# A change to a kernel

A Trainium2 kernel in raw Bass. Each change is traced through the code before it is run; then its result is given, and at the end why.

## The inputs

From the reference program:

~~~python
kernel_name = 'mk_flamingo_gated_d1_seqx_r4_28e059'
~~~

The reference program's inputs, by name, type and shape:

~~~text
x: float32 [16, 256, 512]
ctx_2048: float32 [16, 256, 512]
g_xattn: float32 [1]
g_ffn: float32 [1]
L0_xattn_time_decay: float32 [512]
L0_xattn_time_first: float32 [512]
L0_ffn_router: float32 [512, 8]
L0_ffn_w_up_gate: float32 [8, 512, 704]
L0_ffn_w_down: float32 [8, 352, 512]
L0_ffn_shared_w_up_gate: float32 [512, 2816]
L0_ffn_shared_w_down: float32 [1408, 512]
~~~

## The kernel

This version passes the check below. Parts that the changes do not touch are left out, as marked.

~~~python
from collections import namedtuple
from contextlib import ExitStack
import concourse.bass as bass
from concourse import mybir
F32, F16, U32 = mybir.dt.float32, mybir.dt.float16, mybir.dt.uint32
ALU, ACT, AX = mybir.AluOpType, mybir.ActivationFunctionType, mybir.AxisListType
P = 128
BATCH, STEPS, D = 16, 256, 512
KT = D // P
TILES = BATCH * STEPS // P
UNITS = BATCH
UT = STEPS // P
UN = UT * P
GT = 4
GROUPS = TILES // GT
NTOK = TILES * P
SEG = P + 1
E, TOPK, I, J = 8, 2, 352, 1408
CAP = -(-(NTOK * TOPK * 5) // (E * 4))
ET = CAP // P
CH = 256
EC = CAP // CH
IT = -(-I // P)
IM = [min(P, I - P * m) for m in range(IT)]
JT = J // P
EPS = 1e-5
WS = 2.0 ** 7
HS = 2.0 ** 4
TRASH = E * CAP
WCH = 2 * KT + IT
NPOS = NTOK * TOPK // P + E - 1
START = [max(0, NPOS - ET * (E - e)) for e in range(E)]
# ... lines 33 to 38 stand in the diff
EARLY_LOAD_AT = {((v, m + 1) if m + 1 < JT else (v + 1, 0)): q + 2 for q, (v, m) in enumerate(EARLY_SLOTS) if q + 2 < WCH}
SMALL = 9728
TABS = 6
PSTEPS = 8
PMADE = 10
CMADE = 6 + 6 + 4 + E - 1
HELD = 3
FIRST_HELD = UNITS - HELD
HTILES = HELD * UT
# ... lines 48 to 73 left out
class Unit(namedtuple("Unit", "n i")):
    @property
    def v(self):
        return 2 * self.n + self.i
    @property
    def par(self):
        return self.i % 2
    @property
    def half(self):
        return self.n + self.i // 2
    @property
    def fixed(self):
        return isinstance(self.n, int)
    def shift(self, d):
        return Unit(self.n, self.i + d)
    def exists(self):
# ... lines 90 to 96 stand in the diff
    @property
# ... lines 98 to 105 stand in the diff
def key(u, s):
    return (u.v, s) if u.fixed else None
def build(nc, x, ctx_in, g_x, g_f, t_decay, t_first, router, w_ug, w_dn, s_ug, s_dn, out):
    es = ExitStack()
    with es:
# ... lines 111 to 114 left out
        def sem(name):
            return es.enter_context(nc.semaphore(name))
        xhl_d = nc.dram_tensor("xhl_d", (NTOK, 2 * D), F16, kind="Internal").ap()
        moe_d = nc.dram_tensor("moe_d", (NTOK + 4 * P, D), F32, kind="Internal").ap()
        slot_d = nc.dram_tensor("slot_d", (TRASH + TOPK * NTOK, 2), F32, kind="Internal").ap()
# ... lines 120 to 136 left out
        at = [0]
# ... lines 138 to 152 left out
        UW = 2 * 2 * KT * I
        EW = UW + IT * 2 * D
# ... lines 155 to 157 left out
        at[0] = 0
# ... lines 159 to 170 left out
        fr = [HOMES * EW // 2]
        def freed(words):
            a = acc[:, fr[0]:fr[0] + words]
            fr[0] += words
            return a
# ... lines 176 to 179 left out
        wst = [acc[:, 2 * EW // 2 + D * r:2 * EW // 2 + D * (r + 1)] for r in range(2)]
        assert 2 * EW // 2 + 2 * D <= SMALL
        fr[0] = SMALL
        def small(words, rows=E * ET):
# ... lines 184 to 188 left out
        places = small(NPOS)
# ... lines 190 to 192 left out
        home_row = small(HOMES * HOMES * ET, 1)
        no_home = home_row[:, ET - 1:ET - 1 + NPOS]
        landed = small(NPOS + 1, 1)
        spare_rows = small(NPOS + 1, 1)
        spare = small(NPOS, 1)
        spare_at = small(NPOS, 1)
        lane = small(P, 1)
        ones = small(P, 1)
        begins = small(NPOS * E, 1).rearrange("p (t e) -> p t e", e=E)
        begin = small(NPOS, 1)
        filled = small(E * ET).rearrange("p (e j) -> p e j", e=E)
        counts = small(1 + 2 * E)
        parts = small(2 * E).rearrange("p (a e) -> p a e", a=2)
        own = small(2)
# ... lines 207 to 212 stand in the diff
        tab_rows = srng[0:2 * KT, 1, 0:P]
        prefw = srng[:, 0, 0:2 * P].rearrange("p (m r) -> p m r", m=2)
        ident = sb("ident", [P, P], F32)
        pref = sb("pref", [P, 2, P], F16)
        iotae = sb("iotae", [P, E], F32)
        rowid = sb("rowid", [P, TILES], F32)
# ... lines 219 to 233 left out
        sidx = sb("sidx", [P, 2 * GT], U32)
        stw = sb("stw", [P, TOPK, GT, 2], F32)
        wexp = sb("wexp", [P, 2, GT], F32)
# ... lines 237 to 251 left out
        PL = pb("PL", [P, 512])
        sp_waits = sem("sp_waits"); dve_waits = sem("dve_waits"); pool_waits = sem("pool_waits"); act_waits = sem("act_waits")
        tab_in = sem("tab_in"); tab_turned = sem("tab_turned")
        const_in = sem("const_in"); pmade = sem("pmade"); tabs = sem("tabs")
        exps = sem("exps"); consts = sem("consts"); rhi = sem("rhi"); rlo = sem("rlo")
        x_in = [[sem(f"x_in{p}{k}") for k in range(UT)] for p in range(2)]; v_in = [sem(f"v_in{r}") for r in range(2)]
        bn_done = [sem(f"bn{n}") for n in range(2)]; inv_done = [sem(f"inv{n}") for n in range(2)]
        k_norm = sem("k_norm"); k_turned = sem("k_turned"); v_turned = sem("v_turned"); v_used = sem("v_used")
        ek_ready = sem("ek_ready"); k2_ready = sem("k2_ready")
        d_used = sem("d_used"); scanned_d = sem("scanned_d"); summed_d = sem("summed_d"); nd_ready = sem("nd_ready")
        carried = sem("carried"); scanned = sem("scanned"); summed = sem("summed")
        rcp_done = sem("rcp_done"); y_done = sem("y_done"); y_turned = sem("y_turned"); x2_done = sem("x2_done")
        xln_ready = sem("xln_ready"); xhi_ready = sem("xhi_ready"); xlo_ready = sem("xlo_ready")
        xhl_stored = [sem(f"xhl_stored{r}") for r in range(2)]
        x_turned = [sem(f"x_turned{r}") for r in range(2)]
        logits_ready = sem("logits_ready"); logits_taken = sem("logits_taken"); top_steps = sem("top_steps")
        wu_in = [sem(f"wu_in{r}") for r in range(JT)]
        wd_in = [sem(f"wd_in{r}") for r in range(JT)]
        wu_sc = sem("wu_sc"); wu_hi = sem("wu_hi"); wu_lo = sem("wu_lo"); wu_lo0 = sem("wu_lo0")
        wd_sc = sem("wd_sc"); wd_hi = sem("wd_hi"); wd_lo = sem("wd_lo")
        up_ready = sem("up_ready"); silu_done = sem("silu_done"); h_ready = sem("h_ready")
        hhi_ready = sem("hhi_ready"); hlo_ready = sem("hlo_ready")
        down_ready = sem("down_ready"); down_added = sem("down_added")
        rsteps = sem("rsteps"); pos_ready = sem("pos_ready"); diff_ready = sem("diff_ready"); wexp_ready = sem("wexp_ready")
        tr_steps = sem("tr_steps")
        slots_zeroed = sem("slots_zeroed"); zeros_made = sem("zeros_made"); slots_sent = sem("slots_sent")
        slots_back = sem("slots_back"); slots_turned = sem("slots_turned"); gidx_ready = sem("gidx_ready")
        cmade = sem("cmade"); counts_ready = sem("counts_ready"); psteps = sem("psteps")
        homes_turned = sem("homes_turned"); homes_ready = sem("homes_ready"); drains_ready = sem("drains_ready")
# ... lines 281 to 296 stand in the diff
        eh_turned = sem("eh_turned"); edown_ready = sem("edown_ready"); ostaged = sem("ostaged")
        rows_added = [sem(f"rows_added{r}") for r in range(2)]; moe_started = sem("moe_started")
        sums_in = sem("sums_in")
        combined = sem("combined"); out_stored = sem("out_stored")
        def acc_tile(c):
            return acc[:, bass.ds(c * D, D)]
# ... lines 303 to 310 left out
        MOE_PARTS = FIRST_HELD + 1
# ... lines 312 to 321 left out
        def _(sp):
            def wait_alone(s, v):
                sp.wait_ge(s, v)
                sp.sem_inc(sp_waits, 1)
            def load_x(u, k):
                c = u.tile(k)
                sp.dma_start(acc_tile(c), x_rows[bass.ds(c * P, P), :]).then_inc(x_in[u.par][k], 16)
            def load_ctx(c, r):
                sp.dma_start(ctxb[r], ctx_rows[bass.ds(c * P, P), :]).then_inc(v_in[r], 16)
            def load_u(m):
                for g in range(2):
                    sp.dma_start(ust[m][:, g], ug_v[:, g, m]).then_inc(wu_in[m], 16)
            def load_d(j):
                sp.dma_start(dst[j], dn_v[:, j]).then_inc(wd_in[j], 16)
            def turn_and_store(u, k):
                c = u.tile(k)
                wait_alone(xlo_ready, c + 1)
                if not (u.fixed and u.v < 2):
                    wait_alone(up_ready, JT * (u.v - 1))
                sp.dma_start_transpose(
                    xT[:, u.par, :, :, k * P:(k + 1) * P].rearrange("p h k t -> p (h k) t"), x16[k]).then_inc(x_turned[k], 16)
                sp.dma_start(xhl_d[bass.ds(c * P, P), :], x16[k]).then_inc(xhl_stored[k], 16)
            def start_sums(u):
                wait_alone(down_added, UT * u.v + UT)
                sp.dma_start(moe_d[bass.ds(u.v * UN, UN), :].rearrange("(j p) d -> p j d", p=P),
                             acc[:, bass.ds(u.v * UT * D, UT * D)].rearrange("p (j d) -> p j d", j=UT)).then_inc(moe_started, 16)
# ... lines 348 to 355 stand in the diff
                    k, g = q // 2, q % 2
                    sp.dma_start(wst[r][:, 0:I], w_ug[e, k * P:(k + 1) * P, g * I:(g + 1) * I]).then_inc(ew_in[r], 16)
                else:
                    j = q - 2 * KT
                    sp.dma_start(wst[r][0:IM[j], :], w_dn[e, j * P:j * P + IM[j], :]).then_inc(ew_in[r], 16)
            def unit(u, first=0):
                for s in range(first, JT):
                    if s == 1 and not (u.fixed and not 2 <= u.v < FIRST_HELD + 2):
                        start_sums(u.shift(-2))
                    for v, k in tiles_at("turn_v", u, s):
                        if v.shift(1).exists():
                            wait_alone(v_turned, v.tile(k) + 1)
                            load_ctx(v.tile(k) + 2, k)
                    for m in W_LOAD_AT.get(key(u, s), ()):
                        load_u(m)
                    for v, k in tiles_at("split_x", u, s):
                        turn_and_store(v, k)
                        if v.shift(2).exists():
                            if u.fixed and u.v in (1, 2):
                                sp.wait_ge(wd_lo, 5 if u.v == 1 and k == 0 else 6 if u.v == 1 else JT)
                                sp.wait_ge(wu_lo0, 1)
                                sp.wait_ge(wu_lo, JT - 1)
                            load_x(v.shift(2), k)
                    if key(u, s) in EARLY_LOAD_AT:
                        load_chunk(0, EARLY_LOAD_AT[key(u, s)])
                    for j in D_LOAD_AT.get(key(u, s), ()):
                        load_d(j)
                    if key(u, s) == (0, 7):
                        sp.wait_ge(pmade, PMADE)
                        sp.dma_start(moe_d[NTOK - HTILES * P:NTOK + 4 * P, :].rearrange("(p a) (b c) -> p (a b) c", p=P, c=P),
                                     zeros[:, :].unsqueeze(1).to_broadcast([P, (HTILES + 4) * KT, P])).then_inc(moe_started, 16)
# ... lines 387 to 395 left out
            for v in range(-1, 2):
                unit(Unit(0, v))
            with sp.Fori(*LOOP) as n:
                for i in range(2):
                    unit(Unit(n, i))
            for v in range(2 * LOOP[1], UNITS - 1):
                if v == EARLY_SLOTS[0][0]:
                    sp.wait_ge(moe_started, 16 * EARLY_PARTS)
                    for q in range(2):
                        load_chunk(0, q)
                unit(Unit(0, v))
            def turn_slots(t):
                sp.wait_ge(gathered[t % 4], 16 * (t // 4 + 1))
# ... lines 409 to 419 stand in the diff
            for t in range(NPOS):
                if t + 4 < NPOS:
                    turn_slots(t + 4)
                for e, q in chunks_at(t + LOAD_AHEAD):
                    load_chunk(e, q)
            for r in range(2):
                sp.wait_ge(rows_added[r], 16 * ((NPOS + 1 - r) // 2))
            held = FIRST_HELD * UN
            sp.dma_start(sums, moe_d[held:NTOK, :].rearrange("(j p) d -> p j d", p=P)).then_inc(sums_in, 16)
            for lo in range(0, held, held // 2):
                sp.dma_start(out_rows[lo:lo + held // 2, :].rearrange("(p a) d -> p (a d)", p=P),
                             moe_d[lo:lo + held // 2, :].rearrange("(p a) d -> p (a d)", p=P)).then_inc(out_stored, 16)
            for c in range(FIRST_HELD * UT, TILES):
                sp.wait_ge(combined, HTILES)
                sp.wait_ge(down_added, c + 1)
                sp.dma_start(out_rows[c * P:(c + 1) * P, :], acc[:, c * D:(c + 1) * D]).then_inc(out_stored, 16)
            sp.wait_ge(out_stored, 16 * (2 + HTILES))
            sp.wait_ge(moe_started, 16 * MOE_PARTS)
            for r in range(2):
                sp.wait_ge(xhl_stored[r], 16 * UNITS)
            sp.wait_ge(slots_sent, 16 * TOPK * TILES)
        @block.gpsimd
        def _(pool):
# ... lines 443 to 466 left out
            pool.dma_start(slot_d[0:E * CAP, :].rearrange("(a b) o -> a b o", b=2 * P), zslot).then_inc(slots_zeroed, 16)
            def wait_alone(s, v):
                pool.wait_ge(s, v)
                pool.sem_inc(pool_waits, 1)
            def inv_std(n, c):
# ... lines 472 to 478 left out
                pool.tensor_scalar(nmr[:, n:n + 1], mv[:, n, 0:1], rstd[:, n:n + 1], -1.0, ALU.mult,
                                   ALU.mult).then_inc(inv_done[n], 1)
            def factors(c):
# ... lines 482 to 492 left out
                pool.tensor_tensor(nd_of(c)[:, 1], ekv, e12[:, 1, :].unsqueeze(2).to_broadcast([P, KT, P]),
                                   ALU.mult).then_inc(k2_ready, 1)
# ... lines 495 to 499 left out
                pool.wait_ge(scanned, c + 1)
                pool.tensor_tensor(nd_of(c)[:, 0], nd_of(c)[:, 0], scan_out[:, 0, :, 0:P], ALU.add).then_inc(summed, 1)
            def send_slots(r, t):
                if t == 0:
# ... lines 504 to 511 stand in the diff
            def split_down_lo(m):
                pool.wait_ge(wd_hi, m + 1)
                pool.tensor_tensor(sD[:, m, 1], dst[m], sD[:, m, 0], ALU.subtract).then_inc(wd_lo, 1)
            def hidden_lo(u, m):
# ... lines 516 to 518 left out
                pool.tensor_tensor(hh[:, u.par, m, 1, :], srng[:, r, :], hh[:, u.par, m, 0, :], ALU.subtract).then_inc(hlo_ready, 1)
            def unit(u, first=0):
                for s in range(first, JT):
                    if not (u.fixed and u.v < 0):
                        w = u if s >= 2 else u.shift(-1)
                        if w.exists():
                            hidden_lo(w, (s - 2) % JT)
                    for v, k in tiles_at("factors", u, s):
                        factors(v.tile(k))
                    for v, k in tiles_at("den", u, s):
                        add_den(v.tile(k))
                    for v, k in tiles_at("num", u, s):
                        add_num(v.tile(k))
                    for v, k in tiles_at("add_y", u, s):
                        inv_std(1, v.tile(k))
                    if key(u, s) == (13, 4):
                        expert_tables()
                    if key(u, s) == (13, 5):
                        place_tables()
                    if key(u, s) == (13, 7):
                        home_tables()
                    for v, k in tiles_at("stats_x", u, s):
                        inv_std(0, v.tile(k))
                    for m in UP_LO_AT.get(key(u, s), ()):
                        split_up_lo(m)
                    for m in DN_LO_AT.get(key(u, s), ()):
                        split_down_lo(m)
                    if u.par == 0 and s > 7 and not (u.fixed and (u.v < 2 or u.v == UNITS - 2)):
                        for t in ((0,), (1,), (2, 3))[s - 8]:
                            send_slots(group_route(u.half - 1), t)
                    if u.fixed and u.v == UNITS - 3 and s == 10:
                        send_slots(group_route(u.half), 0)
                    if u.fixed and u.v == UNITS - 2 and s in (0, 2, 4):
                        send_slots(group_route(u.half - 1), 1 + s // 2)
# ... lines 553 to 576 left out
            def home_tables():
# ... lines 578 to 582 left out
                for e in range(E - 2, -1, -1):
                    keep(pool.affine_select(out=home_of, in_=home_of, compare_op=ALU.is_ge, fill=float(e % HOMES),
                                            base=-ET * (e + 1), pattern=[[0, 1]], channel_multiplier=1))
# ... lines 586 to 627 left out
            def gather_rows(t):
                if t >= 4:
                    pool.wait_ge(xg_turned[t % 4], 16 * (t // 4))
                pool.indirect_dma_start(
                    out=xg[t % 4], out_offset=None, in_=xhl_d,
                    in_offset=bass.IndirectOffsetOnAxis(ap=gidx[:, t:t + 1], axis=0)).then_inc(gathered[t % 4], 16)
# ... lines 634 to 652 left out
        def _(act):
# ... lines 654 to 663 left out
            def wait_alone(s, v):
                act.wait_ge(s, v)
                act.sem_inc(act_waits, 1)
# ... lines 667 to 730 left out
            def unit(u, first=0, also=None):
                for s in range(first, JT):
                    for v, k in tiles_at("norm_x2", u, s):
                        norm_x2(v, k)
                    for v, k in tiles_at("norm_k", u, s):
                        norm_k(v.tile(k))
                    for v, k in tiles_at("turn_k", u, s):
                        exp_k(v.tile(k))
                    if u.fixed and u.v >= UNITS - 2:
                        if s == (6 if u.v == UNITS - 2 else 1):
                            exp_diff(LAST[u.par])
                    elif u.par == 1 and s == 8 and not (u.fixed and u.v < 0):
                        exp_diff(group_route(u.half))
                    for m in UP_HI_AT.get(key(u, s), ()):
                        split_up_hi(m)
                    for m in DN_HI_AT.get(key(u, s), ()):
                        split_down_hi(m)
                    if not (u.fixed and u.v < 0):
                        if s > 0:
                            hidden_hi(u, s - 1, buf_of(u))
                        elif not (u.fixed and u.v == 0):
                            hidden_hi(u.shift(-1), JT - 1, u.shift(-1).par)
                        hidden_silu(u, s)
                        if also is not None:
                            also(s)
            def weights_hi(e, q):
                r, n = chunk_home(WCH * e + q)
                act.wait_ge(ew_in[r], n)
                if q < 2 * KT:
                    act.activation(eU[e % HOMES][:, q % 2, 0, q // 2], wst[r][:, 0:I], ACT.Copy, scale=WS).then_inc(ew_hi, 1)
                else:
                    j = q - 2 * KT
                    act.activation(eD[e % HOMES][0:IM[j], j, 0], wst[r][0:IM[j], :], ACT.Copy, scale=WS).then_inc(ew_hi, 1)
# ... lines 764 to 766 left out
            def prologue():
# ... lines 768 to 779 left out
                norm_x2(Unit(0, 0), 0)
                split_up_hi(5)
                norm_k(3)
                norm_x2(Unit(0, 0), 1)
# ... lines 784 to 786 left out
            for v in range(2):
                unit(Unit(0, v))
            with act.Fori(*LOOP) as n:
                for i in range(2):
# ... lines 791 to 797 stand in the diff
                if t >= 2:
                    act.wait_ge(eh_turned, t - 1)
                act.activation(eh[:, t % 2, 0:I], up_set[t % 2][0][:, 0:I], ACT.Silu, scale=1.0 / WS).then_inc(esilu_done, 1)
            def expert_hi(t):
# ... lines 802 to 819 left out
        def _(pe):
# ... lines 821 to 848 left out
            def logits(u, k):
                c = u.tile(k)
                pe.wait_ge(x_turned[k], 16 * (u.v + 1))
                if isinstance(c, int) and c == 0:
                    pe.wait_ge(rlo, 1)
                else:
                    pe.wait_ge(logits_taken, c)
                if k == 1 and u.fixed and u.v == UNITS - 1:
                    pe.wait_ge(rsteps, LAST[0].base + LAST[0].pre + 1)
                elif k == 1 and u.par == 0 and not (u.fixed and u.v == 0):
                    r = group_route(u.half - 1)
                    pe.wait_ge(rsteps, r.base + r.pre + 1)
                for hl in range(2):
                    for kt in range(KT):
                        mm = pe.matmul(PL[:, 0:2 * E], xT[:, u.par, hl, kt, k * P:(k + 1) * P], rt_w[:, :, kt, :],
                                       start=(hl == 0 and kt == 0), stop=(hl == 1 and kt == KT - 1))
                mm.then_inc(logits_ready, 1)
            def positions(r, taken):
                pe.wait_ge(rsteps, r.base + r.pre)
                pe.wait_ge(logits_taken, taken)
                pe.matmul(PL[:, 0:r.nt * E], pref[:, 0, :], ohs[:, 0:r.nt, :], start=True, stop=False)
                pe.matmul(PL[:, 0:r.nt * E], pref[:, 1, :], ohx[:, 0:r.nt, :], start=False, stop=True).then_inc(pos_ready, 1)
            def up_pair(u, m, attend, attend_late):
# ... lines 872 to 889 left out
                            mm = pe.matmul(PU[r][:, gu * UN:(gu + 1) * UN], sU[:, m, gu, a, kt, :], xT[:, u.par, b, kt, :],
                                           start=(kt == 0 and a + b == 0), stop=(kt == KT - 1 and a == 1))
                            done += 1
                mm.then_inc(up_ready, 1)
# ... lines 894 to 900 stand in the diff
                pe.matmul(PR[:, NPOS:2 * NPOS], tokt[:, :, 1], Pm, start=True, stop=True).then_inc(slots_turned, 1)
            def count_all():
                r = LAST[1]
                pe.wait_ge(rsteps, r.base + r.pre + 2)
                pe.matmul(PL[0:E * ET, 0:E], pref[:, 1, 0:E * ET], ohx[:, 0, :], start=True, stop=True).then_inc(counts_ready, 1)
            def place_homes():
                pe.wait_ge(psteps, PSTEPS)
                pe.matmul(PL[0:1, E:E + NPOS], home_of, Pm, start=True, stop=True).then_inc(homes_turned, 1)
                pe.matmul(PL[0:1, E + NPOS:E + 2 * NPOS], one, Pm, start=True, stop=True).then_inc(homes_turned, 1)
            def down_block(u, j):
                if u.fixed and u.v == 0:
                    pe.wait_ge(wd_lo, j + 1)
                elif j == 0:
                    pe.wait_ge(down_added, UT * u.v)
                pe.wait_ge(hlo_ready, JT * u.v + j + 1)
                for t in range(UT):
# ... lines 917 to 921 left out
            def unit(u, first=0):
                for s in range(first, JT):
                    for v, k in tiles_at("turn_k", u, s):
                        turn_k(v, k)
                    def attend():
# ... lines 927 to 946 stand in the diff
                        down_block(u.shift(-1), s - 1)
                        if s == JT - 1:
                            down_block(u.shift(-1), s)
            pe.wait_ge(pmade, PMADE)
            pe.wait_ge(tab_in, 32)
            pe.transpose(PR[:, 0:2 * KT], tab_rows, ident[0:2 * KT, 0:2 * KT]).then_inc(tab_turned, 1)
            def prologue():
                first, second = Unit(0, 0), Unit(0, 1)
                for k in range(UT):
# ... lines 956 to 976 left out
            def expert_up(t, h, between):
                for e in range(E):
                    if START[e] == t:
                        pe.wait_ge(ew_lo, WCH * (e + 1))
# ... lines 981 to 1045 left out
        def _(dve):
            def wait_alone(s, v):
                dve.wait_ge(s, v)
                dve.sem_inc(dve_waits, 1)
# ... lines 1050 to 1121 left out
            def choose_experts(c):
                dve.wait_ge(logits_ready, c + 1)
                dve.tensor_reduce(lt[:, :], PL[:, 0:2 * E].rearrange("p (n e) -> p e n", n=2), AX.X, ALU.add).then_inc(logits_taken, 1)
                wait_alone(logits_taken, c + 1)
                dve.max(top8[:, :], lt[:, :]).then_inc(top_steps, 1)
                wait_alone(top_steps, 4 * c + 1)
                dve.max_index(top8i[:, :], top8[:, :], lt[:, :]).then_inc(top_steps, 1)
                dve.wait_ge(top_steps, 4 * c + 2)
                dve.tensor_copy(topv[:, bass.ds(2 * c, 2)], top8[:, 0:2]).then_inc(top_steps, 1)
                dve.tensor_copy(topi[:, bass.ds(2 * c, 2)], top8i[:, 0:2]).then_inc(top_steps, 1)
            def split_first_lo():
                dve.wait_ge(wu_hi, 1)
                dve.tensor_tensor(sU[:, 0, :, 1], ust[0], sU[:, 0, :, 0], ALU.subtract).then_inc(wu_lo0, 1)
            def hidden(u, m):
# ... lines 1136 to 1138 left out
                dve.scalar_tensor_tensor(out=srng[:, r, :], in0=PU[r][:, UN:2 * UN], scalar=HS / WS, in1=srng[:, r, :],
                                         op0=ALU.mult, op1=ALU.mult).then_inc(h_ready, 1)
            def hidden_lo(u, m, buf):
# ... lines 1142 to 1145 left out
                dve.tensor_tensor(hh[:, buf, m, 1, :], srng[:, r, :], hh[:, buf, m, 0, :], ALU.subtract).then_inc(hlo_ready, 1)
            def slot_indices():
                dve.wait_ge(slots_turned, 2)
                dve.wait_ge(moe_started, 16 * MOE_PARTS)
                dve.memset(eh[:, :, I:IT * P], 0.0)
                dve.tensor_scalar(gidx[:, :], PR[:, 0:NPOS], NTOK + 0.25, NTOK - 0.75, ALU.add, ALU.min).then_inc(gidx_ready, 1)
                dve.tensor_scalar(didx[:, :], PR[:, 0:NPOS], NTOK + 0.25, None, ALU.add).then_inc(gidx_ready, 1)
                dve.tensor_scalar(wslot[:, :], PR[:, NPOS:2 * NPOS], gates[:, 0:1], None, ALU.mult).then_inc(gidx_ready, 1)
            def pstep(n, ins):
                ins.then_inc(psteps, 1)
                wait_alone(psteps, n)
            def place_tiles():
# ... lines 1158 to 1160 left out
                pstep(1, dve.tensor_tensor(filled, PL[0:E * ET, 0:E].unsqueeze(2).to_broadcast([E * ET, E, ET]),
                                           multiples.unsqueeze(1).to_broadcast([E * ET, E, ET]), ALU.is_gt))
                pstep(2, dve.tensor_reduce(counts[:, 1:1 + E], filled, AX.X, ALU.add))
                pstep(3, dve.tensor_tensor_scan(counts[:, 1 + E:1 + 2 * E], counts[:, 0:E], earliest, 0.0, ALU.add, ALU.max))
                flat = parts.rearrange("p a e -> p (a e)")
                pstep(4, dve.tensor_tensor(flat, counts[:, 1:1 + 2 * E], own_tile, ALU.add))
                pstep(5, dve.tensor_tensor(parts, parts, sel.unsqueeze(1).to_broadcast([E * ET, 2, E]), ALU.mult))
                pstep(6, dve.tensor_reduce(own, parts, AX.X, ALU.add))
                pstep(7, dve.scalar_tensor_tensor(out=place, in0=own[:, 0:1], scalar=0.0, in1=own[:, 1:2],
# ... lines 1170 to 1185 stand in the diff
                dve.wait_ge(down_ready, c + 1)
                dve.scalar_tensor_tensor(out=acc_tile(c), in0=PX[t][:, :], scalar=gates[:, 0:1], in1=acc_tile(c),
                                         op0=ALU.mult, op1=ALU.add).then_inc(down_added, 1)
            def step(r, n, ins):
                ins.then_inc(rsteps, 1)
                wait_alone(rsteps, r.base + n)
            def tstep(r, n, ins):
                ins.then_inc(tr_steps, 1)
                wait_alone(tr_steps, 10 * r.i + n)
            def chosen(t, r):
                return t[:, bass.ds(2 * r.c0, 2 * r.nt)].rearrange("p (t n) -> p n t", n=2)
            def route_choices(r):
                wait_alone(top_steps, 4 * (r.c0 + r.nt))
                vg, tg, nt = chosen(topv, r), chosen(topi, r), r.nt
                dve.tensor_tensor(wexp[:, 0, 0:nt], vg[:, 1], vg[:, 0], ALU.subtract).then_inc(diff_ready, 1)
# ... lines 1201 to 1204 left out
                for t in range(1, nt):
                    dve.tensor_tensor(ohx[:, t], ohx[:, t - 1], ohs[:, t - 1], ALU.add).then_inc(rsteps, 1)
                    dve.wait_ge(rsteps, r.base + 3 + t)
            def take_positions(r):
                nt, pre = r.nt, r.pre
                wait_alone(pos_ready, r.i + 1)
                step(r, pre + 1, dve.tensor_copy(pos[:, 0:nt, :], PL[:, 0:nt * E].rearrange("p (t e) -> p t e", e=E)))
                step(r, pre + 2, dve.tensor_tensor(ohx[:, 0], ohx[:, nt - 1], ohs[:, nt - 1], ALU.add))
            def count_slots(r):
                nt, pre = r.nt, r.pre
                for k in range(TOPK):
                    step(r, pre + 3 + k, dve.tensor_tensor(sprod[:, k, 0:nt], oh[:, k, 0:nt], pos[:, 0:nt, :], ALU.mult))
                step(r, pre + 5, dve.tensor_reduce(posk[:, :, 0:nt], sprod[:, :, 0:nt, :], AX.X, ALU.add))
                step(r, pre + 6, dve.tensor_scalar(valid[:, :, 0:nt], posk[:, :, 0:nt], float(CAP), None, ALU.is_lt))
# ... lines 1219 to 1240 stand in the diff
                address_slots(r)
            def unit(u, first=0, also=None):
                for s in range(first, JT):
                    if not (u.fixed and u.v < 0):
                        w = u if s > 0 else u.shift(-1)
# ... lines 1246 to 1249 left out
                    if s == 0 and not (u.fixed and not 2 <= u.v < FIRST_HELD + 2):
                        for t in range(UT):
                            add_down(UT * (u.v - 2) + t, t, PD)
                    for v, k in tiles_at("add_y", u, s):
                        add_y(v.tile(k))
                    for v, k in tiles_at("choose", u, s):
                        if k == 1 and not (u.fixed and u.v == UNITS - 1):
                            choose_experts(v.tile(k))
                    if u.fixed and u.v == UNITS - 1 and s == 0:
                        choose_experts(TILES - 1)
# ... lines 1260 to 1263 left out
                    for v, k in tiles_at("divide", u, s):
                        divide(v.tile(k))
                    for v, k in tiles_at("den", u, s):
                        den(v, k)
# ... lines 1268 to 1286 stand in the diff
                        if s == 9:
                            take_positions(group_route(u.half))
                            if u.fixed and u.v == UNITS - 3:
                                count_slots(group_route(u.half))
                                address_slots(group_route(u.half))
                    elif not (u.fixed and u.v < 2):
# ... lines 1293 to 1327 left out
            def weights_lo(e, q):
                w = WCH * e + q
                r = chunk_home(w)[0]
                dve.wait_ge(ew_hi, w + 1)
                if q < 2 * KT:
                    hi, lo = (eU[e % HOMES][:, q % 2, a, q // 2] for a in range(2))
                    dve.scalar_tensor_tensor(out=lo, in0=wst[r][:, 0:I], scalar=WS, in1=hi,
                                             op0=ALU.mult, op1=ALU.subtract).then_inc(ew_lo, 1)
                else:
                    j = q - 2 * KT
                    hi, lo = (eD[e % HOMES][0:IM[j], j, a] for a in range(2))
                    dve.scalar_tensor_tensor(out=lo, in0=wst[r][0:IM[j], :], scalar=WS, in1=hi,
                                             op0=ALU.mult, op1=ALU.subtract).then_inc(ew_lo, 1)
            def early_lo(v, m):
                if (v, m) in EARLY_AT:
# ... lines 1343 to 1351 stand in the diff
            def expert_hidden(t):
                dve.wait_ge(esilu_done, t + 1)
                dve.scalar_tensor_tensor(out=eh[:, t % 2, 0:I], in0=up_set[t % 2][1][:, 0:I], scalar=HS / WS,
                                         in1=eh[:, t % 2, 0:I], op0=ALU.mult, op1=ALU.mult).then_inc(eh_ready, 1)
            def expert_lo(t):
                dve.wait_ge(ehhi_ready, t + 1)
                dve.tensor_tensor(ehT[:, t % 2, 1, :], PR[:, 0:IT * P], ehT[:, t % 2, 0, :], ALU.subtract).then_inc(ehlo_ready, 1)
            for t in range(NPOS + 1):
                if t == 2:
                    add_down(FIRST_HELD * UT, 0, (PT, PR))
# ... lines 1362 to 1367 left out
            wait_alone(down_added, FIRST_HELD * UT + 2)
# ... lines 1369 to 1390 left out
~~~

## The check

Each version is built for the chip and then run in the instruction-level simulator with its race detector on. The run must end, and the outputs must be finite and agree with the reference within bounds. A version can fail by a data race, a semaphore race, a deadlock, NaN or inf, wrong values, a read of memory that it has not written, or a refusal by the build. The simulator fills memory that was never written with NaN and refuses most reads of bytes that still belong to an earlier tile.

## Change 1, to the kernel above

~~~diff
--- before.py
+++ after.py
@@ -33,6 +33,9 @@
 HOMES = 3
 STAGED = 8
 LOAD_AHEAD = 4
+SECOND = 5
+TABLE_AT = 9
+SECOND_AT = {2: [0], 3: [1, 2], 4: [3], 5: [4], 6: [5, 6], 7: [7], 8: [8, 9], 9: [10]}
 EARLY = 2
 EARLY_SLOTS = [(v, m) for v in (12, 13, 14) for m in (0, 5, 7, 10)][:WCH]
 EARLY_AT = {slot: q for q, slot in enumerate(EARLY_SLOTS)}
@@ -90,7 +93,7 @@
         return not self.fixed or 0 <= self.v < UNITS
     def tile(self, k):
         return UT * self.v + k
-class Route(namedtuple("Route", "i base c0 nt")):
+class Route(namedtuple("Route", "i base c0 nt at")):
     @property
     def pre(self):
         return self.nt + 2
@@ -98,8 +101,8 @@
     def end(self):
         return self.base + self.pre + 8
 def group_route(g):
-    return Route(g, 14 * g, GT * g, GT)
-LAST = [Route(GROUPS - 1, 14 * (GROUPS - 1), TILES - GT, UT), Route(GROUPS, 14 * (GROUPS - 1) + 12, TILES - UT, UT)]
+    return Route(g, 14 * g, GT * g, GT, 0)
+LAST = [Route(GROUPS - 1, 14 * (GROUPS - 1), TILES - GT, UT, 0), Route(GROUPS, 14 * (GROUPS - 1) + 12, TILES - UT, UT, UT)]
 def tiles_at(stage, u, s):
     return [(u.shift(-(o // JT)), k) for k, o in enumerate(STAGE_AT[stage])
             if o % JT == s and u.shift(-(o // JT)).exists()]
@@ -207,6 +210,8 @@
         place = small(1)
         Pm = small(NPOS)
         assert fr[0] <= HOMES * EW // 2
+        wst += wst + [freed(D) for _ in range(SECOND - 2)]
+        assert fr[0] <= HOMES * EW // 2
         sUw = wreg[:, 0:JT * 2048].bitcast(F32)
         wst += [sUw[:, D * r:D * (r + 1)] for r in range(STAGED)]
         sums = sUw[:, STAGED * D:(STAGED + HTILES) * D].rearrange("p (j c) -> p j c", j=HTILES)
@@ -281,16 +286,19 @@
         gathered = [sem(f"gathered{r}") for r in range(4)]
         xg_turned = [sem(f"xg_turned{r}") for r in range(4)]
         def chunk_home(w):
+            if w < WCH:
+                return w % 2, 16 * (w // 2 + 1)
             if w < EARLY * WCH:
-                return w % 2, 16 * (w // 2 + 1)
+                n = w - WCH
+                return 2 + n % SECOND, 16 * (n // SECOND + 1)
             n = w - EARLY * WCH
-            return 2 + n % STAGED, 16 * (n // STAGED + 1)
+            return 2 + SECOND + n % STAGED, 16 * (n // STAGED + 1)
         def chunks_at(t):
             n, m = divmod(t - 1, ET)
             if not 0 <= n < E - EARLY:
                 return []
             return [(n + EARLY, q) for q in range(WCH) if (q // 2 if q < 6 else q - 3) == m]
-        ew_in = [sem(f"ew_in{r}") for r in range(2 + STAGED)]
+        ew_in = [sem(f"ew_in{r}") for r in range(2 + SECOND + STAGED)]
         ew_hi = sem("ew_hi"); ew_lo = sem("ew_lo")
         eup_ready = sem("eup_ready"); esilu_done = sem("esilu_done"); eh_ready = sem("eh_ready")
         ehhi_ready = sem("ehhi_ready"); ehlo_ready = sem("ehlo_ready")
@@ -348,8 +356,10 @@
             def load_chunk(e, q):
                 w = WCH * e + q
                 r = chunk_home(w)[0]
-                if e < EARLY and w >= 2:
+                if e == 0 and w >= 2:
                     sp.wait_ge(ew_lo, w - 1)
+                elif e == 1:
+                    sp.wait_ge(ew_lo, max(WCH, w - SECOND + 1))
                 elif w >= EARLY * WCH + STAGED:
                     sp.wait_ge(ew_lo, w - STAGED + 1)
                 if q < 2 * KT:
@@ -409,11 +419,12 @@
                 if t >= 4:
                     wait_alone(eup_ready, t - 3)
                 sp.dma_start_transpose(xgT[:, t % 4].rearrange("p h k t -> p (h k) t"), xg[t % 4]).then_inc(xg_turned[t % 4], 16)
+            sp.wait_ge(moe_started, 16 * MOE_PARTS)
             for q in range(WCH):
                 load_chunk(1, q)
-            sp.wait_ge(up_ready, JT * UNITS)
             for t in range(4):
                 turn_slots(t)
+            sp.wait_ge(up_ready, JT * UNITS)
             for t in range(LOAD_AHEAD):
                 for e, q in chunks_at(t):
                     load_chunk(e, q)
@@ -504,8 +515,8 @@
                     wait_alone(rsteps, r.end)
                 for k in range(TOPK):
                     pool.indirect_dma_start(
-                        out=slot_d, out_offset=bass.IndirectOffsetOnAxis(ap=sidx[:, 2 * t + k:2 * t + k + 1], axis=0),
-                        in_=stw[:, k, t, :], in_offset=None).then_inc(slots_sent, 16)
+                        out=slot_d, out_offset=bass.IndirectOffsetOnAxis(ap=sidx[:, 2 * (r.at + t) + k:2 * (r.at + t) + k + 1], axis=0),
+                        in_=stw[:, k, r.at + t, :], in_offset=None).then_inc(slots_sent, 16)
             def split_up_lo(m):
                 pool.wait_ge(wu_hi, m + 1)
                 pool.tensor_tensor(sU[:, m, :, 1], ust[m], sU[:, m, :, 0], ALU.subtract).then_inc(wu_lo, 1)
@@ -791,7 +802,10 @@
                     unit(Unit(n, i))
             for v in range(2 * LOOP[1], UNITS - 1):
                 unit(Unit(0, v), 0, lambda m: early_hi(v, m))
-            unit(Unit(0, UNITS - 1), 0, lambda q: weights_hi(1, q))
+            def second_hi(m):
+                for q in SECOND_AT.get(m, ()):
+                    weights_hi(1, q)
+            unit(Unit(0, UNITS - 1), 0, second_hi)
             hidden_hi(Unit(0, UNITS - 1), JT - 1, 2)
             def expert_silu(t):
                 act.wait_ge(eup_ready, t + 1)
@@ -894,7 +908,7 @@
             def turn_table():
                 pe.wait_ge(slots_back, 16)
                 pe.wait_ge(v_used, TILES)
-                pe.wait_ge(psteps, PSTEPS + 4)
+                pe.wait_ge(psteps, PSTEPS + 2)
                 pe.matmul(PR[:, 0:NPOS], tokt[:, :, 0], Pm, start=True, stop=False)
                 pe.matmul(PR[:, 0:NPOS], lane, spare, start=False, stop=False)
                 pe.matmul(PR[:, 0:NPOS], ones, spare_at, start=False, stop=True).then_inc(slots_turned, 1)
@@ -927,20 +941,23 @@
                         for v, k in tiles_at("turn_v", u, s):
                             turn_v(v, k)
                         for v, k in tiles_at("logits", u, s):
-                            logits(v, k)
+                            if key(u, s) != (UNITS - 2, 5):
+                                logits(v, k)
+                        if key(u, s) == (UNITS - 2, 7):
+                            logits(u.shift(1), 0)
                         if u.fixed and u.v >= UNITS - 2:
                             if s == (7 if u.v == UNITS - 2 else 1):
                                 positions(LAST[u.par], TILES - 1 + u.par)
-                            if u.v == UNITS - 1 and s == 4:
+                            if u.v == UNITS - 1 and s == 3:
                                 count_all()
-                            if u.v == UNITS - 1 and s == 8:
+                            if u.v == UNITS - 1 and s == 5:
                                 place_homes()
                         elif u.par == 1 and s == 8 and not (u.fixed and u.v < 0):
                             positions(group_route(u.half), UT * u.v + 3)
                     def attend_late():
                         for v, k in tiles_at("turn_y", u, s):
                             turn_y(v, k)
-                    if u.fixed and u.v == UNITS - 1 and s == JT - 1:
+                    if u.fixed and u.v == UNITS - 1 and s == TABLE_AT:
                         turn_table()
                     up_pair(u, s, attend, attend_late)
                     if s > 0 and not (u.fixed and not 1 <= u.v <= FIRST_HELD):
@@ -1170,16 +1187,16 @@
                                                   op0=ALU.is_gt, op1=ALU.mult))
                 pstep(8, dve.tensor_scalar(Pm, places, place[:, 0:1], None, ALU.is_equal))
             def place_drains():
-                pstep(9, dve.tensor_tensor(begins, places[0:1].unsqueeze(2).to_broadcast([1, NPOS, E]),
+                pstep(12, dve.tensor_tensor(begins, places[0:1].unsqueeze(2).to_broadcast([1, NPOS, E]),
                                            counts[0:1, 1 + E:1 + 2 * E].unsqueeze(1).to_broadcast([1, NPOS, E]), ALU.is_equal))
-                pstep(10, dve.tensor_reduce(begin, begins, AX.X, ALU.max))
+                pstep(13, dve.tensor_reduce(begin, begins, AX.X, ALU.max))
                 dve.scalar_tensor_tensor(out=drains, in0=begin, scalar=16.0, in1=landed[:, 1:1 + NPOS],
                                          op0=ALU.mult, op1=ALU.add).then_inc(drains_ready, 1)
             def place_experts():
                 dve.wait_ge(homes_turned, 2)
-                pstep(11, dve.tensor_scalar(spare, PL[0:1, E + NPOS:E + 2 * NPOS], 1.0, -1.0, ALU.subtract, ALU.mult))
-                pstep(12, dve.tensor_tensor(spare_at, spare, spare_rows[:, 0:NPOS], ALU.mult))
-                pstep(13, dve.scalar_tensor_tensor(out=no_home, in0=PL[0:1, E + NPOS:E + 2 * NPOS], scalar=1.0, in1=no_home,
+                pstep(9, dve.tensor_scalar(spare, PL[0:1, E + NPOS:E + 2 * NPOS], 1.0, -1.0, ALU.subtract, ALU.mult))
+                pstep(10, dve.tensor_tensor(spare_at, spare, spare_rows[:, 0:NPOS], ALU.mult))
+                pstep(11, dve.scalar_tensor_tensor(out=no_home, in0=PL[0:1, E + NPOS:E + 2 * NPOS], scalar=1.0, in1=no_home,
                                                   op0=ALU.subtract, op1=ALU.mult))
                 dve.tensor_tensor(homes, PL[0:1, E:E + NPOS], no_home, ALU.add).then_inc(homes_ready, 1)
             def add_down(c, t, PX):
@@ -1219,22 +1236,22 @@
                 step(r, pre + 7, dve.scalar_tensor_tensor(out=slot[:, :, 0:nt], in0=chosen(topi, r), scalar=float(CAP),
                                                           in1=posk[:, :, 0:nt], op0=ALU.mult, op1=ALU.add))
             def address_slots(r):
-                nt, pre = r.nt, r.pre
+                nt, pre, lo = r.nt, r.pre, r.at
                 rows = rowid[:, bass.ds(r.c0, nt)]
                 if not (isinstance(r.i, int) and r.i == 0):
-                    wait_alone(slots_sent, 16 * TOPK * r.c0)
+                    wait_alone(slots_sent, 16 * TOPK * (r.c0 - lo))
                 for k in range(TOPK):
-                    dve.tensor_copy(stw[:, k, 0:nt, 0], rows).then_inc(tr_steps, 1)
+                    dve.tensor_copy(stw[:, k, lo:lo + nt, 0], rows).then_inc(tr_steps, 1)
                     dve.tensor_scalar(trash[:, k, 0:nt], rows, float(TRASH + NTOK * (k + 1)), None, ALU.add).then_inc(tr_steps, 1)
                 wait_alone(wexp_ready, r.i + 1)
                 tstep(r, 5, dve.tensor_scalar(wexp[:, 0, 0:nt], wexp[:, 1, 0:nt], 1.0, None, ALU.add))
-                tstep(r, 6, dve.reciprocal(stw[:, 0, 0:nt, 1], wexp[:, 0, 0:nt]))
-                dve.tensor_tensor(stw[:, 1, 0:nt, 1], stw[:, 0, 0:nt, 1], wexp[:, 1, 0:nt], ALU.mult).then_inc(tr_steps, 1)
+                tstep(r, 6, dve.reciprocal(stw[:, 0, lo:lo + nt, 1], wexp[:, 0, 0:nt]))
+                dve.tensor_tensor(stw[:, 1, lo:lo + nt, 1], stw[:, 0, lo:lo + nt, 1], wexp[:, 1, 0:nt], ALU.mult).then_inc(tr_steps, 1)
                 sl, tr = slot[:, :, 0:nt], trash[:, :, 0:nt]
                 tstep(r, 8, dve.tensor_tensor(sl, sl, tr, ALU.subtract))
                 tstep(r, 9, dve.tensor_tensor(sl, sl, valid[:, :, 0:nt], ALU.mult))
                 tstep(r, 10, dve.tensor_tensor(sl, sl, tr, ALU.add))
-                step(r, pre + 8, dve.tensor_copy(sidx[:, 0:2 * nt].rearrange("p (t n) -> p n t", n=2), sl))
+                step(r, pre + 8, dve.tensor_copy(sidx[:, 2 * lo:2 * (lo + nt)].rearrange("p (t n) -> p n t", n=2), sl))
             def route_slots(r):
                 take_positions(r)
                 count_slots(r)
@@ -1268,19 +1285,23 @@
                     for v, k in tiles_at("num", u, s):
                         num(v, k)
                     for v, k in tiles_at("choose", u, s):
-                        if k == 0:
+                        if k == 0 and key(u, s) != (UNITS - 2, 5):
                             choose_experts(v.tile(k))
+                    if key(u, s) == (UNITS - 2, 9):
+                        choose_experts(TILES - UT)
                     if u.fixed and u.v >= UNITS - 2:
                         if s == (5 if u.v == UNITS - 2 else 0):
                             route_choices(LAST[u.par])
                         if s == (8 if u.v == UNITS - 2 else 1):
                             route_slots(LAST[u.par])
-                        if u.v == UNITS - 1 and s == 5:
+                        if u.v == UNITS - 1 and s == 4:
                             place_tiles()
-                        if u.v == UNITS - 1 and s == 7:
+                        if u.v == UNITS - 1 and s == 10:
                             place_drains()
+                        if u.v == UNITS - 1 and s == 6:
+                            place_experts()
                         if u.v == UNITS - 1 and s == 9:
-                            place_experts()
+                            slot_indices()
                     elif u.par == 1 and not (u.fixed and u.v < 0):
                         if s == 7:
                             route_choices(group_route(u.half))
@@ -1343,9 +1364,11 @@
                     weights_lo(0, EARLY_AT[v, m])
             for v in range(2 * LOOP[1], UNITS - 1):
                 unit(Unit(0, v), 0, lambda m: early_lo(v, m))
-            unit(Unit(0, UNITS - 1), 0, lambda q: weights_lo(1, q))
+            def second_lo(m):
+                for q in SECOND_AT.get(m, ()):
+                    weights_lo(1, q)
+            unit(Unit(0, UNITS - 1), 0, second_lo)
             end = Unit(0, UNITS - 1)
-            slot_indices()
             hidden(end, JT - 1)
             hidden_lo(end, JT - 2, 2)
             hidden_lo(end, JT - 1, 2)
~~~

### Trace

1. Hunks in order.
- Constants: `SECOND = 5`, `TABLE_AT = 9`, `SECOND_AT`.
- `Route` gains `at`. `LAST[1]` has `at = 2`; every other route has 0.
- `wst` grows by five entries in `acc`. `chunk_home`, `ew_in` and `load_chunk` follow the new ring.
- SP: a `moe_started` wait goes before the expert 1 loads; `up_ready` moves behind `turn_slots(0..3)`.
- Pool: `send_slots` indexes with `r.at`.
- ACT and DVE: expert 1 chunks follow `SECOND_AT`.
- PE: `turn_table` goes to step 9 and waits `psteps` 10. `logits` of unit 15 tile 0 moves from (14,5) to (14,7). `count_all` goes to step 3, `place_homes` to step 5.
- DVE: the `pstep` numbers change and `address_slots` gets offsets. `choose_experts(30)` moves from (14,5) to (14,9). `place_tiles` is at 4, `place_experts` at 6, `slot_indices` at 9, `place_drains` at 10.

2. Rings. `wst += wst + [...]` turns two entries into 2 + 2 + 3 = 7, so the staged ones start at 7 = 2 + SECOND. WCH = 8 + 3 = 11. Expert 1 has w = 11..21: w = 11 takes entry 2 (the same bytes as entry 0), w = 15 entry 6, w = 16 entry 2 again. The wait for w = 16 is `ew_lo` >= max(11, 12) = 12, which means chunk 11 has been split. For w = 21 it is 17, which means chunk 16 has left entry 2. For w = 11..15 the wait is 11, so expert 0 is done with entries 0 and 1. Reuse is covered by `max(WCH, w - SECOND + 1)`.

3. Space. EW = 5632 + 3072 = 8704, so `HOMES * EW // 2` = 13056 words and SMALL = 9728, leaving 3328. The new entries take 1536. The printed small tables come to 71+90+72+72+71+71+128+128+568+71+80+17+16+2+1+71 = 1529, leaving 263 words. Lines 184 to 188 and 190 to 192 are left out, so the total cannot be closed. Tile 26 begins at word 13312, so the area belongs to units up to 12, whose sums have left once `moe_started` reaches 16 * 14. That wait now precedes the loads, and SP issued the last of those stores in unit 14 step 1.

4. Table steps. `place_tiles` ends at `psteps` 8, `place_experts` makes 9, 10 and 11, and `place_drains` 12 and 13, in program order at steps 4, 6 and 10. `turn_table` reads `Pm` (8), `spare` (9) and `spare_at` (10); its wait for PSTEPS + 2 = 10 covers all three.

5. `stw` and `sidx` halves. `LAST[1]` now writes tiles 2 and 3 of the ring while `LAST[0]` uses 0 and 1. `slots_sent` for `LAST[1]` is 16 * 2 * (30 - 2), which means tiles up to 27 were sent, the last earlier users of positions 2 and 3. The offsets on the sender, `2 * (r.at + t) + k`, match the writer.

6. The moved logits. Does each engine still meet the other in unit 14? The tile is UNITS - 1 = 15, k = 0, so c = 30. PE at (14,5) skips it. At (14,7), inside `attend`, the order is `logits(u.shift(1), 0)` and then `positions(LAST[u.par], TILES - 1 + u.par)`, which is `positions(LAST[0], 31)`.

7. `logits` for c = 30 waits `logits_taken` >= 30. Tiles 0 to 29 have been chosen by then, each with `.then_inc(logits_taken, 1)`, so that wait is met. The matmuls fill `PL[:, 0:16]` and `logits_ready` becomes 31.

8. `positions(LAST[0], 31)` then runs `pe.wait_ge(logits_taken, taken)` with taken = 31. The 31st increment comes only from `choose_experts(30)`, as its own `wait_alone(logits_taken, c + 1)` with c + 1 = 31 shows. In the earlier code DVE did that at (14,5), before the wait mattered.

9. Where is it now on DVE? The generic call for k = 0 is guarded by `key(u, s) != (UNITS - 2, 5)`, and the new call stands under `key(u, s) == (UNITS - 2, 9)`. The other printed call, `choose_experts(TILES - 1)`, is for tile 31 in unit 15 step 0. So DVE must finish step 8 of unit 14 first.

10. DVE step 8 of unit 14 holds `if s == (8 if u.v == UNITS - 2 else 1): route_slots(LAST[u.par])`, which the diff keeps. `route_slots` begins with `take_positions(r)`, whose first line is `wait_alone(pos_ready, r.i + 1)`. `LAST[0].i` = GROUPS - 1 = 7, so it waits for `pos_ready` 8.

11. `pos_ready` goes up once per `positions` call, on the last matmul. Groups 0 to 6 give 7. The eighth is `positions(LAST[0], 31)`, the call of step 8 above. It cannot start: PE waits there for `logits_taken` 31, while DVE waits for `pos_ready` 8 at step 8 with the needed choice one step later in its program.

12. Could another engine or an earlier instruction break the circle? `logits_taken` is incremented on the printed lines only in `choose_experts`. An extra increment in left-out lines would make its `c + 1` waits inconsistent. DVE runs its stream in order, so the semaphore wait at step 8 blocks step 9. PE cannot pass its wait either, and `positions` also writes `PL[:, 0:r.nt * E]`, the very columns tile 30's logits occupy, so the wait to 31 is what protects them. The circle holds on every schedule.

13. The remaining places. SP's first four transposes into `xgT` no longer wait for `up_ready`; the storage of `xgT` is in left-out lines, so that stays undecided. `slot_indices` at step 9 needs `slots_turned` 2 from PE step 9, which comes before `up_pair(15, 9)`. All of these lie in unit 15 or later.

14. Weighing. The ring, the table steps and the split `stw` hold up on the printed lines. The circle in unit 14 is certain and comes before all unit 15 changes: PE at step 7 waits for `logits_taken` 31, and DVE at step 8 waits for `pos_ready` 8. The forecast is a deadlock.

Verdict before the run: it deadlocks (chance of passing: 3 in 100).

### Result

The version deadlocked.

~~~text
DeadlockException: Deadlock detected!
simulate(): machine quiescent with 46 timeline(s) still parked — deadlock:
  core 0 I-1881: parked on SemWait { wait: SyncWait { sync_type: semaphore, id: 182, ant_name: Some("hhi_ready"), wait_mode: sem_ge_imm, wait_value: Some(162), wait_reg: None }, receive_overhead_ns: 35 }
  core 0 I-23117: parked on SemWait { wait: SyncWait { sync_type: semaphore, id: 226, ant_name: Some("ew_hi"), wait_mode: sem_ge_imm, wait_value: Some(11), wait_reg: None }, receive_overhead_ns: 7 }
  core 0 I-4317: parked on SemWait { wait: SyncWait { sync_type: semaphore, id: 179, ant_name: Some("up_ready"), wait_mode: sem_ge_imm, wait_value: Some(162), wait_reg: None }, receive_overhead_ns: 4 }
  core 0 I-451: parked on SemWait { wait: SyncWait { sync_type: semaphore, id: 142, ant_name: Some("xlo_ready"), wait_mode: sem_ge_imm, wait_value: Some(32), wait_reg: None }, receive_overhead_ns: 0 }
  core 0 I-7960: parked on SemWait { wait: SyncWait { sync_type: semaphore, id: 148, ant_name: Some("logits_taken"), wait_mode: sem_ge_imm, wait_value: Some(31), wait_reg: None }, receive_overhead_ns: 29 }
[cut]
~~~

## Trying a fix

Steps 8 to 11 found this circle. I-7960 is parked at `logits_taken` 31, and I-4317 at `up_ready` 162 = 14 * 11 + 8, pair (14,7). I-23117, at `ew_hi` 11, holds DVE in early slot (14,7). Hence the choice must precede that slot; (14,6) does.

~~~diff
--- before.py
+++ after.py
@@ -944,5 +944,5 @@
                             if key(u, s) != (UNITS - 2, 5):
                                 logits(v, k)
-                        if key(u, s) == (UNITS - 2, 7):
+                        if key(u, s) == (UNITS - 2, 6):
                             logits(u.shift(1), 0)
                         if u.fixed and u.v >= UNITS - 2:
@@ -1288,5 +1288,5 @@
                         if k == 0 and key(u, s) != (UNITS - 2, 5):
                             choose_experts(v.tile(k))
-                    if key(u, s) == (UNITS - 2, 9):
+                    if key(u, s) == (UNITS - 2, 6):
                         choose_experts(TILES - UT)
                     if u.fixed and u.v >= UNITS - 2:
~~~

PE issues tile 30's logits at (14,6), where DVE chooses. `positions(LAST[0], 31)` at (14,7) then waits only for an earlier DVE step. Both moves stay later than (14,5), and `PL` keeps its waits. DVE step 6 likely needs nothing from PE step 7, but its stages are partly left out. Unit 15 was never reached: `xgT` before `up_ready`, the earlier table and `slot_indices` may hide a second fault. Passing is somewhat likelier than not. Chance of passing: 60 in 100.

The patched version passed the check.

The run confirms that choosing tile 30 at (14,6) ends the deadlock and that unit 15's moves pass with it. The two hunks ran only together, and the version was not run on a chip. The patch cures the fault but gives up part of the delay: step 6 for steps 7 and 9. The cause's "Steps 8 to 11 found this circle" is false for ACT's part and for DVE's parked wait: step 11 has DVE at `pos_ready` 8. That DVE step 6 needs nothing from PE step 7 was guessed at left-out lines.

## Why change 1 failed

The blocked call stands inside an unfinished `up_pair`. `positions` is called from `attend`, ahead of the `mm.then_inc(up_ready, 1)` that would let ACT go on. ACT calls `also(s)` only after `hidden_silu(u, s)`, so the early chunk of that slot never gets its high half, and DVE's `weights_lo` stops for it before the choice. The circle is PE, ACT, DVE. The one that the trace found, through `route_slots` and `pos_ready`, lies behind it.

The rule comes from the code: an in-order engine cannot pass a wait whose increment stands behind it in the circle. Before the change, PE's logits and DVE's choice both stood at step 5, ahead of every one of these waits. A chip would hang too (not run): the Trainium skill's page on debugging hangs lists unsatisfiable semaphore waits as a usual cause.

The trace in hindsight. The forecast was right. Steps 7 to 9 decided it: `logits_taken` 31 is needed at PE step 7 and given at DVE step 9.

Steps 11 and 14 are false in saying that DVE waits for `pos_ready` 8 at step 8 in this run: the message shows `ew_hi` 11, which on the printed lines only DVE's `weights_lo` awaits, for slot (14, 7). The circle of steps 10 to 12 is real but lies behind that one; the patched version has neither.

Step 9 is false in "The other printed call": a fourth one stands under `if k == 1`, for odd tiles, and does not change the finding.

Step 3's total and step 13's `xgT` rested on left-out lines; the patched version keeps both changes, so the check accepts them.

To carry over. When a producer and its consumer move to later steps of two engines' unrolled schedules, list every wait on the consumer's semaphore that stays at its old step, and check that the consumer's engine can reach the increment without anything that comes after that wait.
